# A change to a kernel

A Trainium2 kernel in raw Bass. Each change is traced through the code before it is run; then its result is given, and at the end why.

## The inputs

From the reference program:

~~~python
kernel_name = 'mk_decoder_preln_d2_seqx_r8_7674d2'
~~~

The reference program's inputs, by name, type and shape:

~~~text
x: float32 [16, 64, 256]
ctx_2048: float32 [16, 64, 256]
pos_BxS2: int32 [16, 64]
itok_BxS_4096_4607: int32 [16, 64]
mask_BxS2_ik0: int32 [16, 64]
L0_attn_Wqkv_w: float32 [768, 256]
L0_attn_Wqkv_b: float32 [768]
L0_attn_out_w: float32 [256, 256]
L0_attn_out_b: float32 [256]
L0_xattn_Wq: float32 [256, 256]
L0_xattn_bq: float32 [256]
L0_xattn_Wk: float32 [256, 256]
L0_xattn_bk: float32 [256]
L0_xattn_Wv: float32 [256, 256]
L0_xattn_bv: float32 [256]
L0_xattn_Wo: float32 [256, 256]
L0_xattn_bo: float32 [256]
L0_xattn_ln_gamma: float32 [256]
L0_xattn_ln_beta: float32 [256]
L0_xattn_residual_scale: float32 []
L0_ffn_norm_w: float32 [256]
L0_ffn_gate_w: float32 [32, 256]
L0_ffn_w13: float32 [32, 256, 256]
L0_ffn_w2: float32 [32, 128, 256]
L0_ffn_shared_gate_w: float32 [256, 128]
L0_ffn_shared_up_w: float32 [256, 128]
L0_ffn_shared_down_w: float32 [128, 256]
L1_attn_w_qkv: float32 [768, 256]
L1_attn_w_o: float32 [256, 256]
L1_xattn_Wq: float32 [2048, 256]
L1_xattn_Wk: float32 [512, 256]
L1_xattn_Wv: float32 [512, 256]
L1_xattn_Wo: float32 [256, 2048]
L1_xattn_q_norm_w: float32 [128]
L1_xattn_k_norm_w: float32 [128]
L1_ffn_gate_w: float32 [64, 256]
L1_ffn_gu_w: float32 [64, 128, 256]
L1_ffn_dp_w: float32 [64, 256, 64]
L1_ffn_sh_gate_w: float32 [64, 256]
L1_ffn_sh_up_w: float32 [64, 256]
L1_ffn_sh_down_w: float32 [256, 64]
L1_ffn_sh_gate1_w: float32 [1, 256]
~~~

## The kernel

This version passes the check below. Parts that the changes do not touch are left out, as marked.

~~~python
import numpy as np
import concourse.bass as bass
from concourse import mybir
from contextlib import ExitStack
F32 = mybir.dt.float32
F16 = mybir.dt.float16
BF16 = mybir.dt.bfloat16
I32 = mybir.dt.int32
U32 = mybir.dt.uint32
ALU = mybir.AluOpType
ACT = mybir.ActivationFunctionType
AX = mybir.AxisListType
P = 128
B, S, D = 16, 64, 256
NT = B * S // P
DC = D // P
H = 16
HD = D // H
HG = P // HD
QH = 64 // HD
NP = H // 2
OW = 2 * (HD + 1)
QSCALE = float(HD) ** -0.5
H_UP, W_UP = 32.0, 64.0
PASSES = ((0, 0), (1, 0), (0, 1))
class Store:
# ... lines 27 to 30 left out
    def sb(self, name, shape, dt=F32):
        return self.stack.enter_context(self.nc.sbuf_tensor(name, shape, dt))
# ... lines 33 to 41 left out
    def sems(self, prefix, names):
        return [self.sem(f"{prefix}_{n}") for n in names.split()]
# ... lines 44 to 47 left out
def looped(eng, body, tiles=NT):
    with eng.Fori(0, tiles // 2) as i:
        body(i * 2, 0)
        body(i * 2 + 1, 1)
def skewed(eng, early, mixed, late):
    early(0, 0)
    mixed(0, 0, 1, 1)
    with eng.Fori(0, (NT - 4) // 2) as i:
        mixed(i * 2 + 1, 1, i * 2 + 2, 0)
        mixed(i * 2 + 2, 0, i * 2 + 3, 1)
    mixed(NT - 3, 1, NT - 2, 0)
    mixed(NT - 2, 0, NT - 1, 1)
# ... lines 60 to 74 stand in the diff
        hT = sb(f"{tag}hT", [P, 2, DC, P])
        qT = sb(f"{tag}qT", [P, 2, DC, P])
        KB = sb(f"{tag}KB", [P, DC, QH, P])
        V2 = sb(f"{tag}V2", [P, 2, NP, 2, OW])
        sc = sb(f"{tag}sc", [P, 2, H, S])
        rs = sb(f"{tag}rs", [P, 3, H])
        cn = sb(f"{tag}cn", [P, 2, D])
        cT = sb(f"{tag}cT", [P, 2, DC, P])
# ... lines 83 to 97 stand in the diff
        p_t = ps(f"{tag}pt", [P, 2, 512])
        p_v = ps(f"{tag}pv", [P, 512])
        p_o = ps(f"{tag}po", [P, 512])
        p_qg = p_q[:, 0:D].rearrange("p (g t) -> p g t", g=DC)
        p_kg = p_k[:, 0:D].rearrange("p (g t) -> p g t", g=DC)
        p_h = p_v[:, D:2 * D].rearrange("p (c t) -> p c t", c=DC)
        p_tp = p_t[:, :, :].rearrange("p a (n t) -> p (a n) t", t=P)
        p_sc = p_s[:, :, :].rearrange("p a (h k) -> p (a h) k", k=S)
        p_st = p_s[:, :, :].rearrange("p a (n t) -> p a n t", t=P)
        O = p_o[:, 0:NP * OW].rearrange("p (h d) -> p h d", d=HD + 1)
        (var_ok, rstd_ok, hn_ok, turned, hT_ok, qk_ok, q_out, k_out, v_ok, v_out, s_ok, s_out,
         exp_ok, pt_ok, pt_out, o_ok, o_out, ct_ok, ct_out, proj_ok, zeroed, dve_step, max_ok,
         dvar_ok, drstd_ok, r_step, l_step, res_ok, pool_step, ready, xb_ok) = m.sems(
            tag, "var_ok rstd_ok hn_ok turned hT_ok qk_ok q_out k_out v_ok v_out s_ok s_out"
                 " exp_ok pt_ok pt_out o_ok o_out ct_ok ct_out proj_ok zeroed dve_step max_ok"
                 " dvar_ok drstd_ok r_step l_step res_ok pool_step ready xb_ok")
        block = m.stack.enter_context(nc.Block())
        if ahead:
            block.sync(ahead)
# ... lines 117 to 124 stand in the diff
                col = par * (HD + 1) + HD
                pool.memset(V2[64 * par:64 * par + 64, :, :, :, col:col + 1], 1.0).then_inc(zeroed, 1)
            def root(n):
                u = n % 2
                pool.wait_ge(var_ok, n + 1)
# ... lines 130 to 177 stand in the diff
                act.wait_ge(turned, n + 1)
                act.activation(hT[:, n % 2, :, :], p_h, ACT.Copy).then_inc(hT_ok, 1)
            def q_copy(n):
                u = n % 2
                act.wait_ge(qk_ok, n + 1)
                if causal:
# ... lines 184 to 195 stand in the diff
                    ins = act.activation(sc[:, u, h, :], p_sc[:, h, :], ACT.Exp, bias=nb[:, h:h + 1], scale=QSCALE)
                ins.then_inc(exp_ok, 1)
            def pt_copy(n):
                act.wait_ge(pt_ok, n + 1)
                act.activation(PT[:, n % 2, :, :], p_tp, ACT.Copy).then_inc(pt_out, 1)
# ... lines 201 to 254 stand in the diff
                                  start=True, stop=False, skip_group_check=True)
# ... lines 256 to 262 stand in the diff
                                                KB[rows, g, :, ts], start=not causal, stop=True, skip_group_check=causal)
                        else:
                            for par in range(2):
                                for r in range(2):
                                    rows = slice(64 * r, 64 * r + 64)
                                    ins = pe.matmul(p_st[S * par:S * par + S, r, 2 * g:2 * g + 2, ts],
                                                    qT[rows, u, g, ts], KB[rows, g, par:QH:2, ts], start=True, stop=True)
                ins.then_inc(s_ok, 1)
            def turn_probs(n):
                pe.wait_ge(exp_ok, n + 1)
                for j in range(NP):
# ... lines 274 to 280 stand in the diff
                    pe.wait_ge(res_ok, n)
                E = sc[:, u, :, :].rearrange("p (a c) k -> p a (c k)", c=2)
                for j in range(NP):
                    pr = pair_of(j)
                    for b in range(2):
                        lhs = (E if cross else PT[:, u, :, :])[:, j, S * b:S * b + S]
                        ins = pe.matmul(p_o[S * b:S * b + S, OW * pr:OW * pr + OW], lhs, V2[:, u, pr, b, :], start=True, stop=True)
                ins.then_inc(o_ok, 1)
            def turn_ctx(n):
                pe.wait_ge(o_out, n + 1)
                for c in range(DC):
                    ins = pe.transpose(p_o[:, P * c:P * c + P], cn[:, n % 2, P * c:P * c + P], ident[:, :])
                ins.then_inc(ct_ok, 1)
# ... lines 294 to 335 stand in the diff
                dve.tensor_scalar(mv[:, u, 2:3], mv[:, u, 1:2], 1e-5, None, ALU.add).then_inc(var_ok, 1)
# ... lines 337 to 343 stand in the diff
                    src, mask = bcast(p_kg[:, g, :], 1, QH), bcast(hmask[:, :], 2, P)
# ... lines 345 to 351 stand in the diff
                dve.wait_ge(v_ok, n + 1)
                for b in range(2):
                    for par in range(2):
                        src = p_v[S * b:S * b + S, 0:D].rearrange("p (n a d) -> p n a d", a=2, d=HD)[:, :, par, :]
                        dst_ = V2[64 * par:64 * par + 64, u, :, b, par * (HD + 1):par * (HD + 1) + HD]
# ... lines 357 to 373 stand in the diff
                dve.tensor_reduce(mx[:, :], p_sc, AX.X, ALU.max).then_inc(max_ok, 1)
                dve.wait_ge(max_ok, n + 1)
# ... lines 376 to 444 stand in the diff
    return 16 * len(pairs)
XH, KVH, XD = 16, 4, 128
XSCALE = float(1.0 / np.sqrt(np.float32(XD)))
RH = XD // 2
KEYS = 2 * S
NTAB = B + NT
TWO_PI = 6.283185307179586
PI_A = float(np.frombuffer(np.array([np.float32(TWO_PI).view(np.uint32) & 0xFFFF8000], np.uint32).tobytes(), np.float32)[0])
PI_B = float(np.frombuffer(np.array([np.float32(TWO_PI - PI_A).view(np.uint32) & 0xFFFF8000], np.uint32).tobytes(), np.float32)[0])
PI_C = float(np.float32(TWO_PI - PI_A - PI_B))
ROUND = 12582912.0
PI_MAX = 3.1415925
class Split:
    COLS = DC * (XH + 2 * KVH) * XD
    def __init__(self, g, loaded):
        self.raw = g.sb("xraw", [P, self.COLS])
        self.parts = g.sb("xparts", [P, 2, self.COLS], F16)
        self.loaded, self.high_ok, self.low_ok = loaded, g.sem("xw_high_ok"), g.sem("xw_low_ok")
    def share(self, n):
        return bass.ds(n * (self.COLS // NT), self.COLS // NT)
    def high(self, act, n):
        if type(n) is int and n == 0:
            act.wait_ge(self.loaded, 64)
        act.activation(self.parts[:, 0, self.share(n)], self.raw[:, self.share(n)], ACT.Copy, scale=W_UP)
        act.activation(self.raw[:, self.share(n)], self.raw[:, self.share(n)], ACT.Copy, scale=W_UP).then_inc(self.high_ok, 1)
    def low(self, pool, n):
        pool.wait_ge(self.high_ok, n + 1)
        pool.tensor_tensor(self.parts[:, 1, self.share(n)], self.raw[:, self.share(n)], self.parts[:, 0, self.share(n)],
                           ALU.subtract).then_inc(self.low_ok, 1)
# ... lines 474 to 477 left out
class RopeTables:
    def __init__(self, g, a, room):
# ... lines 480 to 489 left out
        self.loaded, self.step, self.trig, self.made = (g.sem(f"tab_{n}") for n in ("loaded", "step", "trig", "made"))
        self.steps = 0
# ... lines 492 to 496 left out
    def then(self, dve, ins):
        self.steps += 1
        ins.then_inc(self.step, 1)
        dve.wait_ge(self.step, self.steps)
    def angles(self, dve):
        ang, turns = self.ang[:, :, :], self.turns[:, :, :]
        dve.wait_ge(self.loaded, 64)
# ... lines 504 to 516 left out
        turns, red, cos, both = self.turns[:, :, :], self.red[:, 0, :, :], self.red[:, 1, :, :], self.red[:, :, :, :]
# ... lines 518 to 537 left out
def attention128(nc, C, w):
    x, ident, neghalf, ctxT = C["x"], C["ident"], C["neghalf"], C["ctxT"]
    tc, ts = C["rope"].tab_c, C["rope"].tab_s
    m = Store(nc)
    NSQ = XH + 2 * KVH
    with m.stack:
        sb, ps = m.sb, m.ps
        wq, wk, wv, wo, loaded = (w[k] for k in ("wq", "wk", "wv", "wo", "loaded"))
        st = sb("xst", [P, 2, 6])
        mv = sb("xmv", [P, 2, 4])
        hn = sb("xhn", [P, 2, D])
# ... lines 549 to 559 left out
        E = sb("xE", [P, XH, KEYS])
        mx = sb("xmx", [P, XH])
        nb = sb("xnb", [P, XH])
        sm = sb("xsm", [P, XH])
        rc = sb("xrc", [P, XH])
        PT = sb("xPT", [P, 2, 4, P])
# ... lines 566 to 569 left out
        p_o = [ps(f"xpo{i}", [P, 512]) for i in range(2)]
        (stat_ok, var_ok, rstd_ok, hn_ok, ctx_ok, r_ok, sq_ok, rope_ok, v_out, add_ok, ms_ok, sr_ok, ss_ok,
         scaled, t_ok, t_out, s_ok, max_ok, nb_ok, exp_ok, rc_ok, e_ok, o_ok, o_out, proj_ok, x_ok, high_ok, chigh_ok) = m.sems(
# ... lines 573 to 586 left out
        def _(pool):
            def root(n, u):
                pool.wait_ge(var_ok, n + 1)
                pool.tensor_tensor(mv[:, u, 3:4], mv[:, u, 2:3], neghalf[:, 0:1], ALU.pow).then_inc(rstd_ok, 1)
            def add(n, k):
                pool.wait_ge(rope_ok, n * 6 + k + 1)
                blk = qr[:, 4 * k:4 * k + 4, :]
                pool.tensor_tensor(blk, blk, t2[:, k % 2, :, :], ALU.add).then_inc(add_ok, 1)
# ... lines 595 to 617 left out
        def _(act):
            def turned(j, dst, src):
                act.wait_ge(t_ok, j + 1)
                act.activation(dst, src, ACT.Copy).then_inc(t_out, 1)
            def own(t):
                return t.rearrange("p c (b k) -> p c b k", b=2)
            def h_out(n, u, j, bank):
                act.wait_ge(t_ok, j + 1)
                act.activation(hs[:, u, 0, :, :], p_t[bank][:, 0:DC, :], ACT.Copy, scale=H_UP)
                act.activation(kv[:, u, 0, :, :, S:KEYS], own(p_t[bank][:, 0:DC, :]), ACT.Copy, scale=H_UP).then_inc(high_ok, 1)
                act.activation(kv[:, u, 0, :, :, 0:S], own(ctxT[:, :, bass.ds(n * P, P)]), ACT.Copy, scale=H_UP).then_inc(chigh_ok, 1)
# ... lines 629 to 637 left out
            def v_copy(n, u, k):
                act.wait_ge(r_ok, n * 8 + k + 1)
                act.activation(V[:, u, (k - 5) // 2, :, :], p_r[k % 2][:, :, :], ACT.Copy, scale=1.0 / (H_UP * W_UP)).then_inc(v_out, 1)
            def exps(n, k):
# ... lines 642 to 646 left out
                ins.then_inc(exp_ok, 1)
            def pt_copy(n, k, j, bank):
                turned(j, PT[:, k % 2, :, :], p_t[bank][:, :, :])
            def o_copy(n, u, k):
                act.wait_ge(o_ok, n * 4 + k + 1)
                act.activation(OT[:, 8 * (k % 2):8 * (k % 2) + 8, k // 2, :],
                               p_o[(u + k) % 2][:, :].rearrange("p (h q) -> p h q", q=S), ACT.Copy).then_inc(o_out, 1)
# ... lines 654 to 715 left out
        def _(pe):
            def turn_h(n, u, j, bank):
                pe.wait_ge(hn_ok, n + 1)
# ... lines 719 to 735 left out
            def scores(n, k):
                b, half = k // 2, k % 2
                pe.wait_ge(exp_ok, n * 4 + max(k - 1, 0))
# ... lines 739 to 749 left out
            def pv(n, u, k, j):
# ... lines 751 to 755 left out
                if k == 0:
                    pe.wait_ge(v_out, n * 2 + 2)
# ... lines 758 to 761 left out
            def project(n, u, quarter):
                if quarter == 0:
                    pe.wait_ge(o_out, n * 4 + 4)
                for h in range(4 * quarter, 4 * quarter + 4):
                    ins = pe.matmul(p_o[u][:, 0:D], OT[:, h, :, :].rearrange("p b q -> p (b q)"), wo[:, h, :],
                                    start=(h == 0), stop=(h == XH - 1))
                if quarter == 3:
                    ins.then_inc(proj_ok, 1)
# ... lines 770 to 775 left out
            pe.wait_ge(loaded, 64)
# ... lines 777 to 851 left out
        def _(dve):
            def tile_of(n):
                return x[:, bass.ds(n, 1), :].rearrange("p a d -> p (a d)")
            def norm_a(n, u):
                dve.bn_stats(st[:, u, :], tile_of(n))
                dve.drain()
                dve.bn_aggr(mv[:, u, 0:2], st[:, u, :]).then_inc(stat_ok, 1)
                dve.wait_ge(stat_ok, n + 1)
                dve.tensor_scalar(mv[:, u, 2:3], mv[:, u, 1:2], 1e-5, None, ALU.add).then_inc(var_ok, 1)
            def norm_b(n, u):
                dve.wait_ge(rstd_ok, n + 1)
                dve.tensor_scalar(hn[:, u, :], tile_of(n), mv[:, u, 0:1], mv[:, u, 3:4], ALU.subtract, ALU.mult).then_inc(hn_ok, 1)
            def low(n, u, bank):
                own = lambda t: t.rearrange("p c (b k) -> p c b k", b=2)
                dve.wait_ge(high_ok, n + 1)
                dve.scalar_tensor_tensor(hs[:, u, 1, :, :], p_t[bank][:, 0:DC, :], H_UP, hs[:, u, 0, :, :], ALU.mult, ALU.subtract)
                dve.scalar_tensor_tensor(kv[:, u, 1, :, :, S:KEYS], own(p_t[bank][:, 0:DC, :]), H_UP, kv[:, u, 0, :, :, S:KEYS],
                                         ALU.mult, ALU.subtract).then_inc(t_out, 1)
                dve.wait_ge(chigh_ok, n + 1)
                dve.scalar_tensor_tensor(kv[:, u, 1, :, :, 0:S], own(ctxT[:, :, bass.ds(n * P, P)]), H_UP, kv[:, u, 0, :, :, 0:S],
                                         ALU.mult, ALU.subtract).then_inc(ctx_ok, 1)
            def rope(n, i):
                k = RING[i]
                src, blk = p_r[k % 2], qr[:, 4 * i:4 * i + 4, :]
# ... lines 876 to 881 left out
                dve.tensor_reduce(ss[:, 4 * i:4 * i + 4], sq[:, i % 2, :, :], AX.X, ALU.add).then_inc(ss_ok, 1)
# ... lines 883 to 887 left out
            def mean_square(n, part):
                dve.wait_ge(ss_ok, n * 6 + (4, 6)[part])
                dve.tensor_scalar(sv[:, RMS[part]], ss[:, RMS[part]], 1.0 / XD, 1e-6 * (H_UP * W_UP) ** 2, ALU.mult, ALU.add).then_inc(ms_ok, 1)
# ... lines 891 to 895 left out
            def maxes(n, k):
                c = slice(4 * k, 4 * k + 4)
                dve.wait_ge(s_ok, n * 4 + k + 1)
                dve.tensor_reduce(mx[:, c], p_s[k % 2][:, :, :], AX.X, ALU.max).then_inc(max_ok, 1)
                dve.wait_ge(max_ok, n * 4 + k + 1)
                dve.tensor_scalar(nb[:, c], mx[:, c], -XSCALE, None, ALU.mult).then_inc(nb_ok, 1)
            def normalise(n, k):
                c = slice(4 * k, 4 * k + 4)
                dve.wait_ge(exp_ok, n * 4 + k + 1)
                dve.reciprocal(rc[:, c], sm[:, c]).then_inc(rc_ok, 1)
                dve.wait_ge(rc_ok, n * 4 + k + 1)
                dve.tensor_tensor(E[:, c, :], E[:, c, :], bcast(rc[:, c], 2, KEYS), ALU.mult).then_inc(e_ok, 1)
            def residual(n, u):
                dve.wait_ge(proj_ok, n + 1)
                dve.tensor_tensor(tile_of(n), tile_of(n), p_o[u][:, 0:D], ALU.add).then_inc(x_ok, 1)
# ... lines 911 to 976 left out
def moe_dense(nc, C, a, out):
# ... lines 978 to 980 left out
    with m.stack:
# ... lines 982 to 996 left out
        with r.stack:
            gate = r.sb("m1gate", [P, DC, E1 + 1])
            st = r.sb("m1st", [P, NT, 6])
            mv = r.sb("m1mv", [P, NT, 2])
            ve = r.sb("m1ve", [P, NT])
            rstd = r.sb("m1rstd", [P, NT])
            hn = r.sb("m1hn", [P, 2, D])
            hT = r.sb("m1hT", [P, 2, DC, P])
# ... lines 1005 to 1021 left out
            with nc.Block() as block:
                @block.sync
                def _(sp):
# ... lines 1025 to 1032 left out
                def _(pool):
# ... lines 1034 to 1039 left out
                def _(act):
# ... lines 1041 to 1063 left out
                def _(pe):
                    def turn(n, u):
                        pe.wait_ge(hn_ok, n + 1)
                        if type(n) is not int or n >= 2:
                            pe.wait_ge(lo_ok, n - 1)
                        for c in range(DC):
                            ins = pe.transpose(p_t[u][:, c, :], hn[:, u, P * c:P * c + P], ident[:, :])
                        ins.then_inc(t_ok, 1)
# ... lines 1072 to 1090 left out
                def _(dve):
# ... lines 1092 to 1106 left out
                    def low(n, u):
                        dve.wait_ge(hi_ok, n + 1)
                        cols = bass.ds(n * P, P)
                        dve.scalar_tensor_tensor(hs[:, 1, :, cols], p_t[u][:, :, :], H_UP, hs[:, 0, :, cols],
                                                 ALU.mult, ALU.subtract).then_inc(lo_ok, 1)
# ... lines 1112 to 1138 left out
        with e.stack:
# ... lines 1140 to 1162 left out
            with nc.Block() as block:
                @block.sync
                def _(sp):
# ... lines 1166 to 1178 left out
                    rows = out.rearrange("(n p) d -> p n d", p=P)
# ... lines 1180 to 1184 left out
                def _(pool):
# ... lines 1186 to 1190 left out
                def _(act):
# ... lines 1192 to 1218 left out
                def _(pe):
# ... lines 1220 to 1258 left out
                def _(dve):
# ... lines 1260 to 1289 left out
SLOTS = E0 * CAP
ST = CAP // P
DROPPED = 2.0 ** 20
NROWS = 3
class SlotRows:
    def __init__(self, g, C, rope):
        self.C, self.rope = C, rope
        self.w4 = g.sb("w4", [P, NT, K0])
        self.slot = g.sb("slot", [P, 2, NT, K0], U32)
        self.rows = g.sb("rows", [P, NROWS, K0, D])
        self.fetched = [g.sem(f"fetched{u}") for u in range(NROWS)]
        self.summed = g.sem("summed")
    def fetch(self, pool, n):
        if n >= NROWS:
            pool.wait_ge(self.summed, K0 * (n - NROWS + 1))
        for k in range(K0):
            pool.indirect_dma_start(self.rows[:, n % NROWS, k, :], None, self.C["slots_out"],
                                    bass.IndirectOffsetOnAxis(ap=self.slot[:, 0, n, k:k + 1], axis=0),
                                    bounds_check=SLOTS - 1, oob_is_err=False).then_inc(self.fetched[n % NROWS], 16)
    def add(self, dve, n):
        xt = self.C["x"][:, n, :]
# ... lines 1311 to 1314 left out
def moe_slots(nc, C, a, rows):
# ... lines 1316 to 1319 left out
    with m.stack:
# ... lines 1321 to 1352 left out
        with r.stack:
# ... lines 1354 to 1357 left out
            before = r.sb("m0before", [P, P])
            ones = r.sb("m0ones", [P, P])
            st = r.sb("m0st", [P, NT, 6])
            mv = r.sb("m0mv", [P, NT, 2])
# ... lines 1362 to 1365 left out
            hn = r.sb("m0hn", [P, NT, D])
            hT = r.sb("m0hT", [P, 2, DC, P])
# ... lines 1368 to 1387 left out
            with nc.Block() as block:
                @block.sync
                def _(sp):
# ... lines 1391 to 1399 left out
                def _(pool):
# ... lines 1401 to 1407 left out
                    pool.tensor_tensor(ws[:, 1, :], rs_[:, :], ws[:, 0, :], ALU.subtract).then_inc(sl_ok, 1)
# ... lines 1409 to 1411 left out
                    pool.wait_ge(C["zero_ok"], 16)
# ... lines 1413 to 1416 left out
                def _(act):
                    def inputs(n, u):
                        act.wait_ge(t_ok, n + 1)
                        act.activation(hT[:, u, :, :], p_t[u][:, :, :], ACT.Copy).then_inc(hT_ok, 1)
# ... lines 1421 to 1424 left out
                    def high(w, raw, done):
                        act.activation(w, raw, ACT.Copy, scale=W_UP)
                        act.activation(raw, raw, ACT.Copy, scale=W_UP).then_inc(done, 1)
# ... lines 1428 to 1444 left out
                def _(pe):
                    def turn(n, u):
                        pe.wait_ge(h2_ok, n + 1)
                        if type(n) is not int or n >= 2:
                            pe.wait_ge(lo_ok, n - 1)
                        for c in range(DC):
                            ins = pe.transpose(p_t[u][:, c, :], h2[:, bass.ds(n, 1), P * c:P * c + P].rearrange("p a d -> p (a d)"), ident[:, :])
                        ins.then_inc(t_ok, 1)
                    def route(n, u):
                        pe.wait_ge(hT_ok, n + 1)
# ... lines 1455 to 1470 left out
                    pe.wait_ge(loaded, 64)
# ... lines 1472 to 1480 left out
                def _(dve):
# ... lines 1482 to 1488 left out
                    dve.tensor_scalar(ve[:, :], mv[:, :, 1], 1e-5, None, ALU.add).then_inc(var_ok, 1)
                    dve.wait_ge(rstd_ok, 1)
                    dve.tensor_tensor(ms[:, :], mv[:, :, 1], rstd[:, :], ALU.mult).then_inc(step, 1)
# ... lines 1492 to 1494 left out
                    dve.tensor_scalar(ms[:, :], ms[:, :], 1e-6, None, ALU.add).then_inc(ms_ok, 1)
                    def norm(n, u):
                        dve.tensor_scalar(hn[:, bass.ds(n, 1), :].rearrange("p a d -> p (a d)"),
                                          x[:, bass.ds(n, 1), :].rearrange("p a d -> p (a d)"),
                                          mv[:, bass.ds(n, 1), 0:1].rearrange("p a b -> p (a b)"), rstd[:, bass.ds(n, 1)],
                                          ALU.subtract, ALU.mult).then_inc(hn_ok, 1)
                        dve.wait_ge(rr_ok, 1)
                        dve.wait_ge(hn_ok, n + 1)
# ... lines 1503 to 1505 left out
                    def low(n, u):
                        dve.wait_ge(hi_ok, n + 1)
                        cols = bass.ds(n * P, P)
                        dve.scalar_tensor_tensor(hs[:, 1, :, cols], p_t[u][:, :, :], H_UP, hs[:, 0, :, cols],
                                                 ALU.mult, ALU.subtract).then_inc(lo_ok, 1)
# ... lines 1511 to 1515 left out
                    def choose(g):
# ... lines 1517 to 1522 left out
                        dve.tensor_tensor(df[:, tiles, :], top[:, tiles, 0:K0], top[:, tiles, 0:1].to_broadcast([P, HT, K0]),
                                          ALU.subtract).then_inc(df_ok, 1)
# ... lines 1525 to 1554 left out
                    dve.wait_ge(loaded, 64)
# ... lines 1556 to 1563 left out
        with e.stack:
# ... lines 1565 to 1593 left out
            with nc.Block() as block:
                @block.sync
                def _(sp):
# ... lines 1597 to 1624 left out
                def _(pool):
# ... lines 1626 to 1637 left out
                def _(act):
# ... lines 1639 to 1670 left out
                def _(pe):
# ... lines 1672 to 1692 left out
                    def turn(k, u):
                        pe.wait_ge(xin[u], (k - u) * 8 + 16)
                        if type(k) is not int or k >= 2:
                            pe.wait_ge(xl_ok, k - 1)
                        for c in range(DC):
                            for s in range(ST):
                                ins = pe.transpose(p_x[u][:, c, P * s:P * s + P], xg[:, u, s, P * c:P * c + P], ident[:, :])
                        ins.then_inc(xt_ok, 1)
# ... lines 1701 to 1736 left out
                def _(dve):
# ... lines 1738 to 1749 left out
                    def x_low(k, u):
                        dve.wait_ge(xh_ok, k + 1)
                        dve.scalar_tensor_tensor(xs[:, u, 1, :, :], p_x[u][:, :, :], H_UP, xs[:, u, 0, :, :],
                                                 ALU.mult, ALU.subtract).then_inc(xl_ok, 1)
# ... lines 1754 to 1757 left out
                    def a_low(k, u):
                        dve.wait_ge(ah_ok, k + 1)
                        dve.tensor_tensor(ap[:, u, 1, :], ac[:, u, :], ap[:, u, 0, :], ALU.subtract).then_inc(al_ok, 1)
                    rope.angles(dve)
                    for q in range(NCH):
# ... lines 1763 to 1768 left out
                        dve.tensor_tensor(sap[:, q, 1, :], sac[:, q, :], sap[:, q, 0, :], ALU.subtract).then_inc(sal_ok, 1)
                    for n in range(NT):
                        dve.wait_ge(sy_ok, n + 1)
                        dve.scalar_tensor_tensor(x[:, n, :], p_y[n % 2][:, 0, :], 1.0 / W_UP, x[:, n, :],
                                                 ALU.mult, ALU.add).then_inc(sx_ok, 1)
# ... lines 1774 to 1789 left out
def decoder(nc, a, out):
    g = Store(nc, last=True)
    with g.stack:
        C = {"x": g.sb("x", [P, NT, D]), "ident": g.sb("ident", [P, P]), "hmask": g.sb("hmask", [P, QH]),
# ... lines 1794 to 1796 left out
        C["slots_in"] = nc.dram_tensor("slots_in", [SLOTS, D], F32, kind="Internal").ap()
        C["slots_out"] = nc.dram_tensor("slots_out", [SLOTS, D], F32, kind="Internal").ap()
        C["zero_ok"] = zero_ok = g.sem("zero_ok")
# ... lines 1800 to 1802 left out
        def weights(g, tag, names, rows):
            w = {k: g.sb(f"{tag}_{k}", [P, DC, D]) for k in ("wq", "wk", "wv", "wo")}
# ... lines 1805 to 1808 left out
            w["loaded"], w["count"] = g.sem(f"{tag}_loaded"), 16 * len(pairs)
            return w, pairs
        w_a1, load_a1 = weights(g, "a1", (), ())
        w_x = {"wo": g.sb("xwo", [P, XH, D]), "loaded": g.sem("x_loaded")}
        split = Split(g, w_x["loaded"])
        load_x = [(w_x["wo"][:, :, :], a["x_wo"])]
        for k, first, heads in (("wq", 0, XH), ("wk", XH, KVH), ("wv", XH + KVH, KVH)):
            w_x[k], dst = split.block(first, heads)
            load_x.append((dst, a[f"x_{k}"]))
        first = Store(nc)
        w_a0, load_a0 = weights(first, "a0", ("bq", "bk"), ("bv", "bo"))
        w_c0, load_c0 = weights(first, "c0", ("bq", "bk"), ("bv", "bo", "gamma", "beta"))
        with nc.Block() as block:
            @block.sync
            def _(sp):
                n = moved(sp, in_sem, [
                    (C["x"][:, :, :], a["x"]), (C["ident"][:, :], a["ident"]), (C["hmask"][:, :], a["hmask"]),
                    (C["cmask"][:, :], a["cmask"]), (mi[:, :], a["mask"]), (C["rs"][:, :], a["rs"].to_broadcast([P, 1]))])
                moved(sp, w_a0["loaded"], load_a0)
                sp.wait_ge(in_sem, n)
            @block.vector
            def _(dve):
                dve.memset(zeros[:, :], 0.0).then_inc(zeroed, 1)
                dve.memset(C["neghalf"][:, :], -0.5)
                dve.wait_ge(in_sem, 16 * 6)
                dve.tensor_scalar(C["hi"][:, :], mi[:, :], 0.5, 100.0 / QSCALE, ALU.is_gt, ALU.mult).then_inc(mask_ok, 1)
                dve.wait_ge(mask_ok, 1)
                dve.tensor_scalar(C["hi"][:, :], C["hi"][:, :], -50.0 / QSCALE, None, ALU.add).then_inc(mask_ok, 1)
                dve.tensor_scalar(C["rs"][:, :], C["rs"][:, :], 0.0, 0.3, ALU.max, ALU.min).then_inc(mask_ok, 1)
                dve.wait_ge(mask_ok, 3)
# ... lines 1839 to 1855 stand in the diff
    import concourse.bacc as bacc
    from concourse.bass_utils import run_bass_kernel_spmd as run
    nc = bacc.Bacc("TRN2", target_bir_lowering=False, num_devices=1)
    v = {k: np.asarray(t) for k, t in inputs.items()}
    def chunked(t):
        return t.reshape(t.shape[0] // P, P, -1).transpose(1, 0, 2)
    def column(t):
        return t.reshape(DC, P).T
    arrays = {
        "x": v["x"].reshape(NT, P, D).transpose(1, 0, 2),
        "ctxT": chunked(v["ctx_2048"].reshape(B * S, D).T),
        "mask": np.concatenate([v["mask_BxS2_ik0"].T] * 2),
        "rs": v["L0_xattn_residual_scale"].reshape(1, 1),
        "ident": np.eye(P, dtype=np.float32),
        "hmask": (np.arange(P)[:, None] % 64 // HD == np.arange(QH)).astype(np.float32),
        "cmask": np.where(np.arange(S) > np.arange(P)[:, None] % S, np.float32(-1e9 / QSCALE), np.float32(0)),
    }
    for tag, qkv, bias, wo, bo in (("a0", "L0_attn_Wqkv_w", "L0_attn_Wqkv_b", "L0_attn_out_w", "L0_attn_out_b"),
                                   ("a1", "L1_attn_w_qkv", None, "L1_attn_w_o", None)):
        for i, n in enumerate("qkv"):
            arrays[f"{tag}_w{n}"] = chunked(v[qkv][D * i:D * i + D].T)
            if bias:
                part = v[bias][D * i:D * i + D]
                arrays[f"{tag}_b{n}"] = part.reshape(1, D) if n == "v" else column(part)
        arrays[f"{tag}_wo"] = chunked(v[wo].T)
# ... lines 1881 to 1919 left out
~~~

## The check

Each version is built for the chip and then run in the instruction-level simulator with its race detector on. The run must end, and the outputs must be finite and agree with the reference within bounds. A version can fail by a data race, a semaphore race, a deadlock, NaN or inf, wrong values, a read of memory that it has not written, or a refusal by the build. The simulator fills memory that was never written with NaN and refuses most reads of bytes that still belong to an earlier tile.

## Change 1, to the kernel above

~~~diff
--- before.py
+++ after.py
@@ -60,15 +60,18 @@
     late(NT - 1, 1)
 def there(n, count=NT):
     return type(n) is not int or 0 <= n < count
-def attention16(nc, C, tag, kind, w, ahead=None, slots=None, split=None):
-    cross, causal, biased = kind == "cross", kind == "causal", kind == "self"
+def attention16(nc, C, tag, segments, ahead=None, slots=None, split=None):
+    TILES = NT * len(segments)
+    CROSS = NT * [k for k, _ in segments].index("cross") if segments[-1][0] == "cross" else TILES
+    causal, biased = segments[0][0] == "causal", segments[0][0] == "self"
     x, ident, hmask, neghalf, ctxT = C["x"], C["ident"], C["hmask"], C["neghalf"], C["ctxT"]
     m = Store(nc)
     with m.stack:
         sb, ps = m.sb, m.ps
-        wq, wk, wv, wo, loaded, nload = (w[k] for k in ("wq", "wk", "wv", "wo", "loaded", "count"))
-        bq, bk = w.get("bq"), w.get("bk")
-        bv, bo, gamma, beta = (w.get(k) for k in ("bv", "bo", "gamma", "beta"))
+        def of(n, name):
+            return segments[n // NT][1][name]
+        def crossed(n):
+            return n >= CROSS
         st = sb(f"{tag}st", [P, 2, 6])
         mv = sb(f"{tag}mv", [P, 2, 4])
         hn = sb(f"{tag}hn", [P, 2, D])
@@ -83,15 +86,14 @@
         if causal:
             ident16 = sb(f"{tag}ident16", [P, P], BF16)
             cmask16 = sb(f"{tag}cmask16", [P, HG, S], BF16)
-        if cross:
+        if CROSS < TILES:
             dl = sb(f"{tag}dl", [P, 2, D])
             rsbo = sb(f"{tag}rsbo", [P, D])
             dst = sb(f"{tag}dst", [P, 6])
             dmv = sb(f"{tag}dmv", [P, 2, 4])
-        else:
-            mx = sb(f"{tag}mx", [P, H])
-            nb = sb(f"{tag}nb", [P, H])
-            PT = sb(f"{tag}PT", [P, 2, NP, P])
+        mx = sb(f"{tag}mx", [P, H])
+        nb = sb(f"{tag}nb", [P, H])
+        PT = sb(f"{tag}PT", [P, 2, NP, P])
         p_q = ps(f"{tag}pq", [P, 512])
         p_k = ps(f"{tag}pk", [P, 512])
         p_s = ps(f"{tag}ps", [P, 2, 512])
@@ -117,8 +119,14 @@
         def pair_of(j):
             r, g, i = j // 4, j // 2 % 2, j % 2
             return 4 * g + 2 * r + i
+        def wait_loaded(eng, n):
+            if n % NT == 0:
+                w = segments[n // NT][1]
+                eng.wait_ge(w["loaded"], w["count"])
         @block.gpsimd
         def _(pool):
+            if slots:
+                slots.fetch(pool, 1)
             pool.memset(V2[:, :, :, :, :], 0.0).then_inc(zeroed, 1)
             pool.wait_ge(zeroed, 1)
             for par in range(2):
@@ -130,48 +138,42 @@
                 pool.tensor_tensor(mv[:, u, 3:4], mv[:, u, 2:3], neghalf[:, 0:1], ALU.pow).then_inc(rstd_ok, 1)
             def shift(n):
                 pool.wait_ge(hn_ok, n + 1)
-                pool.tensor_tensor(x[:, n, :], x[:, n, :], (beta if cross else bo)[:, :], ALU.add).then_inc(xb_ok, 1)
+                pool.tensor_tensor(x[:, n % NT, :], x[:, n % NT, :], of(n, "beta" if crossed(n) else "bo")[:, :], ALU.add).then_inc(xb_ok, 1)
             def droot(n):
-                u = n % 2
-                pool.wait_ge(dvar_ok, n + 1)
+                u, i = n % 2, n - CROSS
+                pool.wait_ge(dvar_ok, i + 1)
                 pool.tensor_tensor(dmv[:, u, 3:4], dmv[:, u, 2:3], neghalf[:, 0:1], ALU.pow).then_inc(drstd_ok, 1)
-                pool.wait_ge(drstd_ok, n + 1)
+                pool.wait_ge(drstd_ok, i + 1)
                 pool.wait_ge(xb_ok, n + 1)
-                xt, d = x[:, n, :], dl[:, u, :]
+                xt, d = x[:, i, :], dl[:, u, :]
                 for k, (dst_, src, other, op) in enumerate((
                         (d, d, dmv[:, u, 0:1].to_broadcast([P, D]), ALU.subtract), (d, d, dmv[:, u, 3:4].to_broadcast([P, D]), ALU.mult),
-                        (d, d, gamma[:, :], ALU.mult), (xt, xt, d, ALU.add))):
+                        (d, d, of(n, "gamma")[:, :], ALU.mult), (xt, xt, d, ALU.add))):
                     pool.tensor_tensor(dst_, src, other, op).then_inc(pool_step, 1)
-                    pool.wait_ge(pool_step, n * 4 + k + 1)
+                    pool.wait_ge(pool_step, i * 4 + k + 1)
             if slots:
                 pool.wait_ge(zeroed, 3)
-                for n in range(1, NROWS):
-                    slots.fetch(pool, n)
                 for n in range(NT):
                     root(n)
-                    if n + NROWS < NT:
-                        slots.fetch(pool, n + NROWS)
+                    if n + 2 < NT:
+                        slots.fetch(pool, n + 2)
                         if n < 4:
                             slots.rope.product(pool, (2, 3, 6, 7)[n])
                 for i in (0, 1, 4, 5):
                     slots.rope.product(pool, i)
-            elif biased:
-                for n in range(NT):
+            else:
+                for n in range(2):
                     root(n)
                     shift(n)
-            else:
-                root(0)
-                root(1)
-                shift(0)
-                shift(1)
-                for n in range(NT):
-                    if n + 2 < NT:
+                for n in range(TILES):
+                    if n + 2 < TILES:
                         root(n + 2)
                         shift(n + 2)
-                    split.low(pool, n)
-                    if n >= 1:
+                    if crossed(n):
+                        split.low(pool, n - CROSS)
+                    if crossed(n - 1):
                         droot(n - 1)
-                droot(NT - 1)
+                droot(TILES - 1)
         @block.scalar
         def _(act):
             def h_out(n):
@@ -184,12 +186,13 @@
                     act.activation(qT[:, u, :, :], p_qg, ACT.Copy).then_inc(q_out, 1)
                 else:
                     for g in range(DC):
-                        ins = act.activation(qT[:, u, g, :], p_qg[:, g, :], ACT.Identity, bias=(bk if cross else bq)[:, g:g + 1])
+                        bias = of(n, "bk" if crossed(n) else "bq")
+                        ins = act.activation(qT[:, u, g, :], p_qg[:, g, :], ACT.Identity, bias=bias[:, g:g + 1])
                     ins.then_inc(q_out, 1)
             def exps(n):
                 u = n % 2
                 act.wait_ge(s_out, n + 1)
-                if cross:
+                if crossed(n):
                     act.activation(sc[:, u, :, :], sc[:, u, :, :], ACT.Exp, scale=QSCALE).then_inc(exp_ok, 1)
                     return
                 for h in range(H):
@@ -201,54 +204,58 @@
             def ct_copy(n):
                 act.wait_ge(ct_ok, n + 1)
                 act.activation(cT[:, n % 2, :, :], p_o[:, 0:D].rearrange("p (c t) -> p c t", c=DC), ACT.Copy).then_inc(ct_out, 1)
-            act.wait_ge(loaded, nload)
+            wait_loaded(act, 0)
             h_out(0)
+            h_out(1)
             q_copy(0)
-            h_out(1)
-            if split:
-                split.high(act, 0)
-            for n in range(NT):
+            for n in range(TILES):
                 exps(n)
-                if n + 1 < NT:
+                if n + 1 < TILES:
+                    wait_loaded(act, n + 1)
                     q_copy(n + 1)
                 if n >= 1:
                     ct_copy(n - 1)
-                if not cross:
+                if not crossed(n):
                     pt_copy(n)
-                if n + 2 < NT:
+                if n + 2 < TILES:
                     h_out(n + 2)
-                if split and n + 1 < NT:
-                    split.high(act, n + 1)
-            ct_copy(NT - 1)
+                if crossed(n):
+                    split.high(act, n - CROSS)
+            ct_copy(TILES - 1)
         @block.tensor
         def _(pe):
             def turn(n):
                 pe.wait_ge(hn_ok, n + 1)
-                if n >= 1:
+                if n == 1:
+                    pe.wait_ge(hT_ok, 1)
+                elif n >= 2:
                     pe.wait_ge(v_out, n)
                 for c in range(DC):
                     ins = pe.transpose(p_h[:, c, :], hn[:, n % 2, P * c:P * c + P], ident[:, :])
                 ins.then_inc(turned, 1)
             def source(n, c):
-                return ctxT[:, c, P * n:P * n + P] if cross else hT[:, n % 2, c, :]
+                return ctxT[:, c, P * (n - CROSS):P * (n - CROSS) + P] if crossed(n) else hT[:, n % 2, c, :]
             def qk(n):
                 pe.wait_ge(hT_ok, n + 1)
-                for out, weight, own in ((p_kg, wq if cross else wk, True), (p_qg, wk if cross else wq, not cross)):
+                cross = crossed(n)
+                for out, weight, own in ((p_kg, of(n, "wq" if cross else "wk"), True), (p_qg, of(n, "wk" if cross else "wq"), not cross)):
                     for g in range(DC):
                         for c in range(DC):
                             src = hT[:, n % 2, c, :] if own else source(n, c)
                             ins = pe.matmul(out[:, g, :], weight[:, c, P * g:P * g + P], src, start=(c == 0), stop=(c == DC - 1))
                 ins.then_inc(qk_ok, 1)
             def values(n):
+                if n == 0:
+                    pe.wait_ge(hT_ok, 2)
                 for c in range(DC):
-                    ins = pe.matmul(p_v[:, 0:D], source(n, c), wv[:, c, :], start=(c == 0), stop=(c == DC - 1))
+                    ins = pe.matmul(p_v[:, 0:D], source(n, c), of(n, "wv")[:, c, :], start=(c == 0), stop=(c == DC - 1))
                 ins.then_inc(v_ok, 1)
             def scores(n):
                 u = n % 2
                 pe.wait_ge(q_out, n + 1)
                 pe.wait_ge(k_out, n + 1)
                 if n >= 1:
-                    pe.wait_ge(s_out if cross else exp_ok, n)
+                    pe.wait_ge(s_out if crossed(n - 1) else exp_ok, n)
                 if causal:
                     for r in range(2):
                         pe.matmul(p_s[:, r, :], ident16[:, :], cmask16[:, :, :].rearrange("p h k -> p (h k)"),
@@ -256,7 +263,7 @@
                 for g in range(DC):
                     for b in range(2):
                         ts = slice(S * b, S * b + S)
-                        if not cross:
+                        if not crossed(n):
                             for r in range(2):
                                 rows = slice(64 * r, 64 * r + 64)
                                 ins = pe.matmul(p_s[S * b:S * b + S, r, 256 * g:256 * g + 256], qT[rows, u, g, ts],
@@ -274,7 +281,7 @@
                     ins = pe.transpose(p_tp[:, j, :], sc[:, n % 2, 2 * j:2 * j + 2, :].rearrange("p a k -> p (a k)"), ident[:, :])
                 ins.then_inc(pt_ok, 1)
             def pv(n):
-                u = n % 2
+                u, cross = n % 2, crossed(n)
                 pe.wait_ge(exp_ok if cross else pt_out, n + 1)
                 pe.wait_ge(v_out, n + 1)
                 if n >= 1:
@@ -294,42 +301,45 @@
             def project(n):
                 pe.wait_ge(ct_out, n + 1)
                 for c in range(DC):
-                    ins = pe.matmul(p_o[:, D:2 * D], cT[:, n % 2, c, :], wo[:, c, :], start=(c == 0), stop=(c == DC - 1))
+                    ins = pe.matmul(p_o[:, D:2 * D], cT[:, n % 2, c, :], of(n, "wo")[:, c, :], start=(c == 0), stop=(c == DC - 1))
                 ins.then_inc(proj_ok, 1)
-            pe.wait_ge(loaded, nload)
+            wait_loaded(pe, 0)
             pe.wait_ge(zeroed, 3)
             if causal:
                 pe.wait_ge(ready, 1)
             turn(0)
+            turn(1)
             qk(0)
             values(0)
-            turn(1)
             scores(0)
-            for n in range(NT):
-                if n + 1 < NT:
+            for n in range(TILES):
+                if n + 1 < TILES:
+                    wait_loaded(pe, n + 1)
                     qk(n + 1)
                 if n >= 1:
                     turn_ctx(n - 1)
-                if n + 1 < NT:
+                if n + 1 < TILES:
                     values(n + 1)
-                if not cross:
+                if not crossed(n):
                     turn_probs(n)
                 if n >= 1:
                     project(n - 1)
-                if n + 1 < NT:
+                if n + 1 < TILES:
                     scores(n + 1)
-                if n + 2 < NT:
+                if n + 2 < TILES:
                     turn(n + 2)
                 pv(n)
-            turn_ctx(NT - 1)
-            project(NT - 1)
+            turn_ctx(TILES - 1)
+            project(TILES - 1)
         @block.vector
         def _(dve):
             def norm_a(n):
                 u = n % 2
                 if slots:
                     slots.add(dve, n)
-                dve.bn_stats(st[:, u, :], x[:, n, :])
+                if n >= NT:
+                    dve.wait_ge(res_ok, n - NT + 1)
+                dve.bn_stats(st[:, u, :], x[:, n % NT, :])
                 dve.drain()
                 dve.bn_aggr(mv[:, u, 0:2], st[:, u, :]).then_inc(dve_step, 1)
                 dve.wait_ge(dve_step, n + 1)
@@ -337,7 +347,7 @@
             def norm_b(n):
                 u = n % 2
                 dve.wait_ge(rstd_ok, n + 1)
-                dve.tensor_scalar(hn[:, u, :], x[:, n, :], mv[:, u, 0:1], mv[:, u, 3:4], ALU.subtract, ALU.mult).then_inc(hn_ok, 1)
+                dve.tensor_scalar(hn[:, u, :], x[:, n % NT, :], mv[:, u, 0:1], mv[:, u, 3:4], ALU.subtract, ALU.mult).then_inc(hn_ok, 1)
             def k_mask(n):
                 dve.wait_ge(qk_ok, n + 1)
                 for g in range(DC):
@@ -345,7 +355,7 @@
                     if causal:
                         ins = dve.tensor_tensor(KB[:, g, :, :], src, mask, ALU.mult)
                     else:
-                        ins = dve.scalar_tensor_tensor(KB[:, g, :, :], src, (bq if cross else bk)[:, g:g + 1], mask, ALU.add, ALU.mult)
+                        ins = dve.scalar_tensor_tensor(KB[:, g, :, :], src, of(n, "bq" if crossed(n) else "bk")[:, g:g + 1], mask, ALU.add, ALU.mult)
                 ins.then_inc(k_out, 1)
             def v_copy(n):
                 u = n % 2
@@ -357,17 +367,17 @@
                         if causal:
                             ins = dve.tensor_copy(dst_, src)
                         else:
-                            bias = bv[S * b:S * b + S, :].rearrange("p (n a d) -> p n a d", a=2, d=HD)[:, :, par, :]
+                            bias = of(n, "bv")[S * b:S * b + S, :].rearrange("p (n a d) -> p n a d", a=2, d=HD)[:, :, par, :]
                             ins = dve.tensor_tensor(dst_, src, bias, ALU.add)
                 ins.then_inc(v_out, 1)
             def soft(n):
                 u = n % 2
                 dve.wait_ge(s_ok, n + 1)
-                if cross:
+                if crossed(n):
                     E = sc[:, u, :, :].rearrange("p (r a c) k -> p r a (c k)", r=2, c=2)
                     for b in range(2):
                         ts = slice(S * b, S * b + S)
-                        ins = dve.tensor_scalar(E[:, :, :, ts], p_st[:, :, :, ts], -50.0 / QSCALE, C["hi"][:, 2 * n + b:2 * n + b + 1],
+                        ins = dve.tensor_scalar(E[:, :, :, ts], p_st[:, :, :, ts], -50.0 / QSCALE, C["hi"][:, 2 * (n - CROSS) + b:2 * (n - CROSS) + b + 1],
                                                 ALU.max, ALU.min)
                     ins.then_inc(s_out, 1)
                     return
@@ -376,69 +386,66 @@
                 dve.tensor_scalar(nb[:, :], mx[:, :], -QSCALE, None, ALU.mult).then_inc(s_out, 1)
             def o_norm(n):
                 u, sums = n % 2, O[:, :, HD]
+                before = n + max(n - CROSS, 0)
                 dve.wait_ge(o_ok, n + 1)
-                steps = 5 if cross else 1
+                if crossed(n):
+                    dve.scalar_tensor_tensor(rs[:, 1, :], sums, 1e-8, sums, ALU.mult, ALU.add).then_inc(r_step, 1)
+                    dve.wait_ge(r_step, before + 1)
+                    before += 1
+                    sums = rs[:, 1, :]
                 dve.reciprocal(rs[:, 0, :], sums).then_inc(r_step, 1)
-                dve.wait_ge(r_step, n * steps + 1)
-                if cross:
-                    dve.tensor_tensor(rs[:, 1, :], sums, rs[:, 0, :], ALU.mult).then_inc(r_step, 1)
-                    dve.wait_ge(r_step, n * steps + 2)
-                    dve.tensor_scalar(rs[:, 1, :], rs[:, 1, :], 1e-8, None, ALU.add).then_inc(r_step, 1)
-                    dve.wait_ge(r_step, n * steps + 3)
-                    dve.reciprocal(rs[:, 2, :], rs[:, 1, :]).then_inc(r_step, 1)
-                    dve.wait_ge(r_step, n * steps + 4)
-                    dve.tensor_tensor(rs[:, 0, :], rs[:, 0, :], rs[:, 2, :], ALU.mult).then_inc(r_step, 1)
-                    dve.wait_ge(r_step, n * steps + 5)
+                dve.wait_ge(r_step, before + 1)
                 dve.tensor_tensor(cn[:, u, :].rearrange("p (h d) -> p h d", d=HD), O[:, :, 0:HD], bcast(rs[:, 0, :], 2, HD),
                                   ALU.mult).then_inc(o_out, 1)
             def residual(n):
-                u, proj = n % 2, p_o[:, D:2 * D]
+                u, proj, i = n % 2, p_o[:, D:2 * D], n - CROSS
                 dve.wait_ge(proj_ok, n + 1)
-                if cross:
-                    if n >= 2:
-                        dve.wait_ge(pool_step, (n - 1) * 4)
+                if crossed(n):
+                    if i >= 2:
+                        dve.wait_ge(pool_step, (i - 1) * 4)
                     dve.scalar_tensor_tensor(dl[:, u, :], proj, C["rs"][:, 0:1], rsbo[:, :], ALU.mult, ALU.add).then_inc(res_ok, 1)
                     dve.wait_ge(res_ok, n + 1)
                     dve.bn_stats(dst[:, :], dl[:, u, :])
                     dve.drain()
                     dve.bn_aggr(dmv[:, u, 0:2], dst[:, :]).then_inc(l_step, 1)
-                    dve.wait_ge(l_step, n + 1)
+                    dve.wait_ge(l_step, i + 1)
                     dve.tensor_scalar(dmv[:, u, 2:3], dmv[:, u, 1:2], 1e-5, None, ALU.add).then_inc(dvar_ok, 1)
                     return
                 if biased:
                     dve.wait_ge(xb_ok, n + 1)
                 dve.tensor_tensor(x[:, n, :], x[:, n, :], proj, ALU.add).then_inc(res_ok, 1)
-            dve.wait_ge(loaded, nload)
+            wait_loaded(dve, 0)
             dve.wait_ge(zeroed, 3)
             if causal:
                 dve.tensor_copy(ident16[:, :], ident[:, :])
                 dve.tensor_copy(cmask16[:, :, :], bcast(C["cmask"][:, :], 1, HG)).then_inc(ready, 1)
-            if cross:
-                dve.tensor_scalar(rsbo[:, :], bo[:, :], C["rs"][:, 0:1], None, ALU.mult).then_inc(ready, 1)
-                dve.wait_ge(ready, 1)
             norm_a(0)
             norm_b(0)
+            norm_a(1)
+            norm_b(1)
             k_mask(0)
             v_copy(0)
-            norm_a(1)
-            norm_b(1)
             soft(0)
-            for n in range(NT):
+            for n in range(TILES):
                 if n >= 1:
                     o_norm(n - 1)
-                if n + 2 < NT:
+                if n + 2 < TILES:
                     norm_a(n + 2)
-                if n + 1 < NT:
+                if n + 1 < TILES:
+                    wait_loaded(dve, n + 1)
+                    if n + 1 == CROSS:
+                        dve.tensor_scalar(rsbo[:, :], of(n + 1, "bo")[:, :], C["rs"][:, 0:1], None, ALU.mult).then_inc(ready, 1)
+                        dve.wait_ge(ready, 1)
                     k_mask(n + 1)
                     v_copy(n + 1)
-                if n + 2 < NT:
+                if n + 2 < TILES:
                     norm_b(n + 2)
                 if n >= 1:
                     residual(n - 1)
-                if n + 1 < NT:
+                if n + 1 < TILES:
                     soft(n + 1)
-            o_norm(NT - 1)
-            residual(NT - 1)
+            o_norm(TILES - 1)
+            residual(TILES - 1)
 def moved(sp, done, pairs):
     for dst, src in pairs:
         sp.dma_start(dst, src).then_inc(done, 16)
@@ -1839,17 +1846,16 @@
         def ahead(sp):
             sp.dma_start(C["ctxT"][:, :, :], a["ctxT"]).then_inc(w_c0["loaded"], 16)
             moved(sp, w_c0["loaded"], load_c0)
-            w_c0["count"] += 16
             sp.dma_start(C["slots_in"].rearrange("(p a s) d -> p a (s d)", p=P, a=16), bcast(zeros[:, :], 1, 16)).then_inc(zero_ok, 16)
             moved(sp, w_a1["loaded"], load_a1)
             moved(sp, w_x["loaded"], load_x)
+        w_c0["count"] += 16
         with first.stack:
-            attention16(nc, C, "a0", "self", w_a0, ahead=ahead)
-            attention16(nc, C, "c0", "cross", w_c0, split=split)
+            attention16(nc, C, "a0", (("self", w_a0), ("cross", w_c0)), ahead=ahead, split=split)
         rows = SlotRows(g, C, RopeTables(g, a, split.raw))
         C["rope"] = rows.rope
         moe_slots(nc, C, a, rows)
-        attention16(nc, C, "a1", "causal", w_a1, slots=rows)
+        attention16(nc, C, "a1", (("causal", w_a1),), slots=rows)
         attention128(nc, C, w_x)
         moe_dense(nc, C, a, out)
 def kernel(**inputs):
~~~

### Trace

1. Hunks in the diff's order.
- Signature: `kind, w` become `segments`. `TILES`, `CROSS`, `of`, `crossed` are new.
- Buffers: `mx`, `nb`, `PT` now coexist with `dl`, `rsbo`, `dst`, `dmv`.
- `wait_loaded` replaces the waits on `loaded`; `slots.fetch(pool, 1)` moves to the head of Pool.
- Pool: `shift` and `droot` are re-indexed; the loops are merged; later fetches are `n + 2`.
- ACT: bias choice, `h_out(1)` before `q_copy(0)`, `split.high` at the end of a trip.
- PE: `turn` waits (`hT_ok` 1 for n = 1, `v_out` n from n = 2), `turn(1)` before `qk(0)`, and `values(0)` waits for `hT_ok` 2. This touches bank `p_v`, which also holds `p_h`.
- DVE: `norm_a` waits on `res_ok`; `o_norm` takes fewer steps; `norm_a(1)`/`norm_b(1)` move earlier; `rsbo` is made at n + 1 = CROSS.
- Decoder: one merged call, with the count raised outside `ahead`.

2. Constants: NT = 8. The merged call has TILES = 16, CROSS = 8. The causal call has TILES = CROSS = 8, so `crossed` is always false there. SBUF growth over the old self call is `dl` 2048 + `rsbo` 1024 + `dst` 24 + `dmv` 32 = 3128 bytes. The whole total cannot be formed from the printed lines, and this growth is small.

3. Fetches in a1. The old code fetched 1 and 2 first, then 3 to 7. The new code fetches 1, then 2 to 7 at n = 0 to 5. Each index from 1 is fetched once. `fetch(3)` waits for `summed` ≥ K0, which `add(0)` raises before `var_ok` 1. The rows come from an earlier block. No gap is visible.

4. Does the shared `x` stay ordered across the segments? `norm_a(8)` runs in DVE trip 6 and waits for `res_ok` 1, raised by `residual(0)` in trip 1. `shift(8)` waits for `hn_ok` 9, after `norm_b(8)`. `droot(8)` uses i = 0, waits for `dvar_ok` 1 and `xb_ok` 9, and steps `pool_step` 1 to 4. `residual(10)` waits for `pool_step` 4 before rewriting `dl[:, 0]`. These counts agree.

5. `r_step` in `o_norm`: at n = 7, `before` = 7 and the wait is 8. At n = 8, `before` = 8: the first step waits for 9, the reciprocal for 10. At n = 9, `before` = 10 and the waits are 11 and 12. The counts hold. The value is 1/(s·(1 + 1e-8)), against the old (1/s)·1/(s/s + 1e-8); both are 1/s to rounding.

6. Possible deadlock at the joint with `split`. Pool trip 8 runs `root(10)`, `shift(10)`, then `low(0)`, waiting for `high_ok` 1. ACT trip 8 reaches `high(0)` after `h_out(10)`, which needs `turned` 11, then `hn_ok` 11, then `rstd_ok` 11, which `root(10)` already gave. Pool trip 10 ends in `droot(9)`, needing `residual(9)` in DVE trip 10, after `norm_b(12)`, whose root came first in Pool trip 10. No cycle.

7. Is the bank `p_v` still guarded in the prologue? The old order was `values(0)`, then `turn(1)` with `pe.wait_ge(v_out, 1)`. That wait also held back every later PE write of `p_v`, `values(1)` included. The new PE order by hand:
- `turn(0)`; `turn(1)` waits for `hT_ok` 1;
- `qk(0)` waits for `hT_ok` 1;
- `values(0)` waits for `hT_ok` 2 and writes `p_v[:, 0:D]`, raising `v_ok` 1;
- `scores(0)` waits for `q_out` 1 and `k_out` 1;
- trip 0: `qk(1)` waits for `hT_ok` 2 (already met), then `values(1)`.
`values(1)` has no wait of its own, because `if n == 0` covers only tile 0. It writes `p_v[:, 0:D]` again.

8. The reader is DVE `v_copy(0)`, four instructions reading `p_v[S * b:S * b + S, 0:D]` after `v_ok` 1, with `v_out` raised on the last. Could another wait order it before `values(1)`? `k_out` 1 is raised by `k_mask(0)`, which precedes `v_copy(0)` on DVE, so it says nothing about the copy. `q_out` 1 and `hT_ok` 2 come from ACT, which has waited for `loaded`, `turned` and `qk_ok` only. `zeroed` and the load waits are earlier still. PE's first `v_out` wait is in `turn(2)` (value 2), after `values(1)`. `pv(0)` also comes later. The pair is unordered: PE write against DVE read, same bytes, same bank. The Trainium skill's PSUM page says that bank and quadrant sharing by two engines must be guarded by semaphore, and that a collision corrupts reads.

9. A middle trip for contrast: `values(2)` in trip 1 follows `turn(2)` of trip 0, which waited for `v_out` 2, so `v_copy(1)` is done. Only tile 1 is exposed, in both the a0 and the a1 calls.

10. Second place: who orders the c0 weights before Pool reads them? `shift(8)` reads `of(8, "beta")` in Pool trip 6. Pool never calls `wait_loaded`. It waits for `hn_ok` 9, raised by `norm_b(8)` in DVE trip 6. DVE's wait for c0 `loaded` is `wait_loaded(dve, n + 1)` at n = 7, one trip later; ACT and PE likewise at n = 7. The old cross call had DVE wait for `loaded` before any norm, which covered Pool. So the DMA into `beta` and the Pool read are unordered as well. `shift(9)` and `gamma` fall after the DVE wait and are covered.

11. Remaining: `w_c0["count"] += 16` happens before the call, and `ahead` puts the ctxT DMA on the same semaphore, so the totals match. `rsbo` is built after `wait_loaded(dve, 8)` and before `residual(8)`. Both close.

12. Weighing: the `values(1)` against `v_copy(0)` pair lacks an ordering edge on every schedule and comes first, in a0's opening trip. The `beta` read is a second unordered pair. No count error or cycle competes with them. Wrong values could follow from the overwrite, but the race detector should report the unordered access first. The forecast is a data race.

Verdict before the run: it fails with a data race (chance of passing: 4 in 100).

### Result

The version was refused by the build.

~~~text
AssertionError: scalar_tensor_tensor: in0 and in1 cannot both be in PSUM; an instruction reads at most one non-scalar input from PSUM (copy one to SBUF first)
  line 1854, in decoder: attention16(nc, C, "a0", (("self", w_a0), ("cross", w_c0)), ahead=ahead, split=split)
  line 334, in attention16: @block.vector
  line 431, in _: o_norm(n - 1)
  line 392, in o_norm: dve.scalar_tensor_tensor(rs[:, 1, :], sums, 1e-8, sums, ALU.mult, ALU.add).then_inc(r_step, 1)
~~~

## Trying a fix

The build refuses `scalar_tensor_tensor` at line 392 because in0 and in1 both lie in PSUM. Line 431, `o_norm(n - 1)`, reaches it for a crossed tile. There `sums` is `O[:, :, HD]`, a view of `p_o`, and the change's new line passes it twice. The old chain never paired two PSUM inputs. A repair must give the instruction at most one PSUM input: here s + 1e-8·s is s·(1 + 1e-8), one `tensor_scalar` with the same `r_step` increment. The printed `scalar_tensor_tensor` calls elsewhere read at most one PSUM tensor. The two unordered pairs of trace steps 7, 8 and 10 remain behind the refusal: `values(1)` needs `v_out` 1, and `shift(8)` needs the c0 load before it reads `beta`. Both get waits.

~~~diff
--- before.py
+++ after.py
@@ -138,4 +138,5 @@
                 pool.tensor_tensor(mv[:, u, 3:4], mv[:, u, 2:3], neghalf[:, 0:1], ALU.pow).then_inc(rstd_ok, 1)
             def shift(n):
+                wait_loaded(pool, n)
                 pool.wait_ge(hn_ok, n + 1)
                 pool.tensor_tensor(x[:, n % NT, :], x[:, n % NT, :], of(n, "beta" if crossed(n) else "bo")[:, :], ALU.add).then_inc(xb_ok, 1)
@@ -248,4 +249,6 @@
                 if n == 0:
                     pe.wait_ge(hT_ok, 2)
+                elif n == 1:
+                    pe.wait_ge(v_out, 1)
                 for c in range(DC):
                     ins = pe.matmul(p_v[:, 0:D], source(n, c), of(n, "wv")[:, c, :], start=(c == 0), stop=(c == DC - 1))
@@ -390,5 +393,5 @@
                 dve.wait_ge(o_ok, n + 1)
                 if crossed(n):
-                    dve.scalar_tensor_tensor(rs[:, 1, :], sums, 1e-8, sums, ALU.mult, ALU.add).then_inc(r_step, 1)
+                    dve.tensor_scalar(rs[:, 1, :], sums, 1.0 + 1e-8, None, ALU.mult).then_inc(r_step, 1)
                     dve.wait_ge(r_step, before + 1)
                     before += 1
~~~

The new `tensor_scalar` has one PSUM input and keeps the `r_step` counts. Its factor rounds to 1.0 in fp32, as the sum it replaces rounds to s. Of PE's work `v_copy(0)` needs only `qk(0)` and `values(0)` and what comes before them, so the wait for `v_out` 1 closes no cycle; the load wait depends on DMAs alone. Allocation had already passed in the merged call. What remains is an unseen race at the joint or in left-out lines, so a pass is likely. Chance of passing: 85 in 100.

The patched version passed the check.

The run confirms that the patched version builds and passes the check; it was not run on a chip. The patch cures the refusal: `tensor_scalar` has one PSUM input and keeps the `r_step` counts. Since `1.0 + 1e-8` rounds to 1.0 in fp32, the instruction writes `sums` unchanged, which is also the value that the refused form rounds to. The waits in `values` and `shift` follow from the code, but no run tested either alone.

## Why change 1 failed

The deciding rule is in the message and in the Trainium skill's PSUM page: a VectorE instruction takes at most one non-scalar input from PSUM. The old cross branch kept to it: `dve.reciprocal(rs[:, 0, :], sums)` has one PSUM input, and the `tensor_tensor` after it read `sums` together with the SBUF operand `rs[:, 0, :]`.

On a chip. The build refuses this version, so no program exists and nothing reaches a chip.

The trace in hindsight. Step 5 went wrong. It recounted `r_step` and the algebra of the new `o_norm` but never asked which memory `sums` lies in. `O = p_o[:, 0:NP * OW].rearrange(...)` is printed, and `sums` stands twice in the new call, so the refusal could be found before the run. The arithmetic of step 5 is right.

Step 12 ranked faults of the run only. A refusal by the build comes before any race, so its forecast of a data race missed the fault met first.

Steps 7 and 8 name an unordered pair that the printed code supports: `values(1)` against `v_copy(0)`. The failing version never ran, so no run showed it. The patched version closes it with `pe.wait_ge(v_out, 1)` for n == 1. Step 10's unordered read of `beta` in `shift(8)` was not shown by a run either, and the patched version closes it with `wait_loaded(pool, n)` at the head of `shift`.

To carry over. When a change gives a VectorE instruction two tensor inputs, be they two tensors or one name used twice, trace each through its views to its allocation and count the non-scalar PSUM inputs, before recounting semaphores or looking for races.
